# Gated linear attention gating a top-2 mixture of eight experts

A Trainium2 kernel in raw Bass, and a series of changes to it. Each change is traced through the code, then its result is given.

The kernel runs 16 blocks of 512 tokens through a five-stage software pipeline: each call of `phase` handles block n at `at(2)` (load, normalise), n - 1 at `at(1)` (project, route), n - 2 at `at(0)` (expert up-projections, decays), n - 3 at `at(-1)` (states, last experts) and n - 4 at `at(-2)` (output). Each phase has eight slots `e`, and every compute engine walks the same slots in its own queue. TensorE writes eight PSUM banks: four for expert hidden values, two for expert outputs, one for the attention state and `misc_ps`, which several stages share. ScalarE evaluates the table functions and copies PSUM out, VectorE and GpSimd do the arithmetic, and the sync engine issues the loads and stores. Semaphores, most with targets computed from the block number, order producers against consumers and the reuse of buffers.

## The inputs

The reference program's inputs, by name, type and shape:

~~~text
L0_attn_inputs: float32 [32, 256, 128]
L0_attn_Wq: float32 [128, 64]
L0_attn_Wk: float32 [128, 64]
L0_attn_Wg1: float32 [128, 16]
L0_attn_Wg2: float32 [16, 64]
L0_attn_Wv: float32 [128, 128]
L0_attn_Wg: float32 [128, 128]
L0_attn_bg: float32 [128]
L0_attn_Wo: float32 [128, 128]
L0_ffn_router_w: float32 [8, 128]
L0_ffn_w1: float32 [8, 128, 256]
L0_ffn_w2: float32 [8, 256, 128]
~~~

## The kernel

This version passes the check below.

~~~python
from contextlib import ExitStack
import concourse.bass as bass
from concourse import mybir
ALU = mybir.AluOpType
ACT = mybir.ActivationFunctionType
AX_X = mybir.AxisListType.X
F32 = mybir.dt.float32
F16 = mybir.dt.float16
U32 = mybir.dt.uint32
P = 128
TILES = 4
TOK = TILES * P
HEADS, DK, DV = 16, 4, 8
KW = HEADS * DK
SW = HEADS * DK * DV
EXPERTS = 8
FH = 2
GATE_NORM = 16.0
EPS = 1e-5
CQ, CK, CG, CR, CV, CO, CW = 0, 64, 128, 192, 200, 328, 456
def gla_moe_kernel(nc, x, Wq, Wk, Wg1, Wg2, Wv, Wg, bg, Wo, router_w, w1, w2, out):
    blocks = x.shape[0] * x.shape[1] // TOK
    assert blocks % 2 == 0 and blocks >= 8
    xb = x.rearrange("(n s) (c p) d -> n p (s c) d", s=2, p=P)
    ob = out.rearrange("(n s) (c p) d -> n p (s c) d", s=2, p=P)
    with ExitStack() as ctx:
        def sb(name, shape, dt=F32):
            return ctx.enter_context(nc.sbuf_tensor(name, shape, dt))
        def sem(name):
            return ctx.enter_context(nc.semaphore(name))
        def ps(name):
            return ctx.enter_context(nc.psum_tensor(name, [P, 512], F32))
        h_ps = [ps(f"h_ps{i}") for i in range(4)]
        y_ps = [ps(f"y_ps{i}") for i in range(2)]
        state_ps = ps("state_ps")
        misc_ps = ps("misc_ps")
        wall = sb("wall", [P, CW])
        wall_hi, wall_lo = sb("wall_hi", [P, CW], F16), sb("wall_lo", [P, CW], F16)
        w1_raw, w2_raw = sb("w1_raw", [P, EXPERTS, 256]), sb("w2_raw", [P, EXPERTS, FH, P])
        w1_hi, w1_lo = sb("w1_hi", [P, EXPERTS, 256], F16), sb("w1_lo", [P, EXPERTS, 256], F16)
        w2_hi, w2_lo = sb("w2_hi", [P, EXPERTS, FH, P], F16), sb("w2_lo", [P, EXPERTS, FH, P], F16)
        wo = sb("wo", [P, P])
        wg1_in, wg2_in, router_in = sb("wg1_in", [P, 16]), sb("wg2_in", [16, KW]), sb("router_in", [EXPERTS, P])
        wg1_t = sb("wg1_t", [16, P])
        vmean = sb("vmean", [P, HEADS])
        bg_row, ones_row, bias = sb("bg_row", [1, P]), sb("ones_row", [1, P]), sb("bias", [P, P])
        ident, tri, first_half = sb("ident", [P, P]), sb("tri", [P, P]), sb("first_half", [P, P])
        second_half, last_row, decay_sum = sb("second_half", [P, P]), sb("last_row", [P, P]), sb("decay_sum", [P, P])
        expert_no = sb("expert_no", [P, TILES, EXPERTS])
        minus_half = sb("minus_half", [P, TILES * HEADS])
        x_in = [sb(f"x_in{i}", [P, TILES, P]) for i in range(2)]
        x_res = [sb(f"x_res{i}", [P, TILES, P]) for i in range(2)]
        y_out = [sb(f"y_out{i}", [P, TILES, P]) for i in range(2)]
        acc = [sb(f"acc{i}", [P, TILES, P]) for i in range(2)]
        attn = [sb(f"attn{i}", [P, TOK]) for i in range(2)]
        xt_hi = [sb(f"xt_hi{i}", [P, TOK], F16) for i in range(2)]
        xt_lo = [sb(f"xt_lo{i}", [P, TOK], F16) for i in range(2)]
        proj = [sb(f"proj{i}", [P, TILES, CW]) for i in range(2)]
        q_dec, k_dec, carry_dec = sb("q_dec", [P, TILES, KW]), sb("k_dec", [P, TILES, KW]), sb("carry_dec", [P, 2, KW])
        mix = [sb(f"mix{i}", [P, TILES, EXPERTS]) for i in range(2)]
        stats, moments = sb("stats", [P, TILES, 6]), sb("moments", [P, TILES, 2])
        var_eps, rstd = sb("var_eps", [P, TILES]), sb("rstd", [P, TILES])
        xn = sb("xn", [P, TILES, P])
        kg_neg, kg_exp, kg_ln, log_g = (sb(n, [P, TILES, KW]) for n in ("kg_neg", "kg_exp", "kg_ln", "log_g"))
        e_pos, e_neg = sb("e_pos", [P, TILES, KW]), sb("e_neg", [P, TILES, KW])
        top, top_no = sb("top", [P, TILES, 8]), sb("top_no", [P, TILES, 8], U32)
        top_nof, gap, gap_t = sb("top_nof", [P, TILES, 8]), sb("gap", [P, TILES]), sb("gap_t", [P, TILES])
        p1, p2 = sb("p1", [P, TILES]), sb("p2", [P, TILES])
        pick1, pick2 = sb("pick1", [P, TILES, EXPERTS]), sb("pick2", [P, TILES, EXPERTS])
        kv = [sb(f"kv{i}", [P, SW]) for i in range(4)]
        carry = [sb(f"carry{i}", [P, SW]) for i in range(2)]
        qs = [sb(f"qs{i}", [P, SW]) for i in range(2)]
        o, o_sq = sb("o", [P, TILES, P]), sb("o_sq", [P, TILES, P])
        o_var, o_r = sb("o_var", [P, TILES * HEADS]), sb("o_r", [P, TILES * HEADS])
        o_ve, o_ln = sb("o_ve", [P, TILES * HEADS]), sb("o_ln", [P, TILES * HEADS])
        gate_in, gate_t, gate = (sb(n, [P, TILES, P]) for n in ("gate_in", "gate_t", "gate"))
        o_n, go = sb("o_n", [P, TILES, P]), sb("go", [P, TILES, P])
        go_t = sb("go_t", [P, TOK])
        sil_t, fin1, fin2 = (sb(n, [P, TOK]) for n in ("sil_t", "fin1", "fin2"))
        h_act = [[sb(f"h_act{i}{f}", [P, TOK]) for f in range(FH)] for i in range(2)]
        h_hi = [[sb(f"h_hi{i}{f}", [P, TOK], F16) for f in range(FH)] for i in range(4)]
        h_lo = [[sb(f"h_lo{i}{f}", [P, TOK], F16) for f in range(FH)] for i in range(4)]
        w_small, w_moe, consts, ones_made = sem("w_small"), sem("w_moe"), sem("consts"), sem("ones_made")
        wprep, wprep_pe, split_done = sem("wprep"), sem("wprep_pe"), sem("split_done")
        dve_past = sem("dve_past")
        x_loaded = [sem(f"x_loaded{i}") for i in range(2)]
        res_loaded = [sem(f"res_loaded{i}") for i in range(2)]
        stored = [sem(f"stored{i}") for i in range(2)]
        ln_step, rstd_done, xn_done = sem("ln_step"), sem("rstd_done"), sem("xn_done")
        xt_turned, xt_hi_done, xt_lo_done = sem("xt_turned"), sem("xt_hi_done"), sem("xt_lo_done")
        proj_done, proj_copied = sem("proj_done"), sem("proj_copied")
        router_step, gap_done, gap_t_done, mix_done = sem("router_step"), sem("gap_done"), sem("gap_t_done"), sem("mix_done")
        kg_neg_done, kg_exp_done, kg_ln_done, log_g_done = (
            sem("kg_neg_done"), sem("kg_exp_done"), sem("kg_ln_done"), sem("log_g_done"))
        decay_done, e_done, q_done, k_done = sem("decay_done"), sem("e_done"), sem("q_done"), sem("k_done")
        kv_done, state_done, carry_done = sem("kv_done"), sem("state_done"), sem("carry_done")
        qs_done, o_done, o_sq_done, o_var_done, o_ve_done, o_ln_done, o_r_done = (
            sem("qs_done"), sem("o_done"), sem("o_sq_done"), sem("o_var_done"), sem("o_ve_done"), sem("o_ln_done"),
            sem("o_r_done"))
        gate_in_done, gate_t_done, gate_done, o_n_done, go_done = (
            sem("gate_in_done"), sem("gate_t_done"), sem("gate_done"), sem("o_n_done"), sem("go_done"))
        go_turned, go_t_done, wo_done, attn_done = sem("go_turned"), sem("go_t_done"), sem("wo_done"), sem("attn_done")
        up_done, gelu_done = sem("up_done"), sem("gelu_done")
        lo_done = [sem(f"lo_done{f}") for f in range(FH)]
        down_done, added = sem("down_done"), sem("added")
        sil_done, fin1_done, fin2_done, out_done = sem("sil_done"), sem("fin1_done"), sem("fin2_done"), sem("out_done")
        STATE_SLOTS = (0, 2, 4, 5)
        def wait(eng, s, value):
            if not isinstance(value, int) or value > 0:
                eng.wait_ge(s, value)
        def phases(eng, phase):
            def run(pair, k, least, most):
                def at(d):
                    i = k + d
                    return (2 * pair + i, pair + i // 2, i % 2) if least <= d <= most else None
                phase(at)
            run(0, -2, 2, 2)
            run(0, -1, 1, 2)
            run(0, 0, 0, 2)
            run(0, 1, -1, 2)
            run(0, 2, -2, 2)
            with eng.Fori(1, blocks // 2 - 2) as pair:
                run(pair, 1, -2, 2)
                run(pair, 2, -2, 2)
            run(0, blocks - 3, -2, 2)
            run(0, blocks - 2, -2, 1)
            run(0, blocks - 1, -2, 0)
            run(0, blocks, -2, -1)
            run(0, blocks + 1, -2, -2)
        block = ctx.enter_context(nc.Block())
        @block.sync
        def _(sp):
            sp.dma_start(x_in[0][:, :, :], xb[0]).then_inc(x_loaded[0], 16)
            for dst, src in ((wall[:, CQ:CQ + KW], Wq), (wall[:, CK:CK + KW], Wk), (wall[:, CV:CV + P], Wv),
                             (wall[:, CO:CO + P], Wg), (wg1_in[:, :], Wg1), (wg2_in[:, :], Wg2),
                             (router_in[:, :], router_w), (wo[:, :], Wo),
                             (bg_row[:, :], bg.rearrange("(a n) -> a n", a=1))):
                sp.dma_start(dst, src).then_inc(w_small, 16)
            sp.dma_start(w1_raw[:, :, :], w1.rearrange("e d f -> d e f")).then_inc(w_moe, 16)
            sp.dma_start(w2_raw[:, :, :, :], w2.rearrange("e (h p) d -> p e h d", p=P)).then_inc(w_moe, 16)
            def phase(at):
                if at(2) and not (isinstance(at(2)[0], int) and at(2)[0] == 0):
                    n, half, par = at(2)
                    wait(sp, xn_done, n - 1)
                    sp.dma_start(x_in[par][:, :, :], xb[n]).then_inc(x_loaded[par], 16)
                if at(-1):
                    m, mh, mp = at(-1)
                    wait(sp, out_done, m - 1)
                    sp.dma_start(x_res[mp][:, :, :], xb[m]).then_inc(res_loaded[mp], 16)
                if at(-2):
                    b, bh, bp = at(-2)
                    wait(sp, out_done, b + 1)
                    sp.dma_start(ob[b], y_out[bp][:, :, :]).then_inc(stored[bp], 16)
            phases(sp, phase)
            sp.wait_ge(stored[0], 16 * (blocks // 2))
            sp.wait_ge(stored[1], 16 * (blocks // 2))
        @block.gpsimd
        def _(pool):
            pool.memset(ones_row[:, :], 1.0).then_inc(ones_made, 1)
            made = 0
            for m, v in ((ident, 0.0), (tri, 1.0), (first_half, 1.0), (second_half, 1.0), (last_row, 1.0),
                         (carry[0], 0.0), (carry[1], 0.0), (minus_half, -0.5)):
                pool.memset(m[:, :], v).then_inc(consts, 1)
                made += 1
            for e in range(EXPERTS):
                pool.memset(expert_no[:, :, e:e + 1], float(e)).then_inc(consts, 1)
                made += 1
            pool.wait_ge(consts, made)
            for m, op, base, rows, cols, fill in (
                    (ident, ALU.not_equal, 0, 1, -1, 1.0),
                    (tri, ALU.is_ge, 0, -1, 1, 0.0),
                    (first_half, ALU.is_ge, P // 2 - 1, -1, 0, 0.0),
                    (second_half, ALU.is_ge, -(P // 2), 1, 0, 0.0),
                    (last_row, ALU.is_ge, 1 - P, 1, 0, 0.0)):
                pool.affine_select(out=m[:, :], in_=m[:, :], compare_op=op, fill=fill, base=base,
                                   pattern=[[cols, P]], channel_multiplier=rows).then_inc(consts, 1)
            def outer(b, bp, j):
                if j == 0:
                    wait(pool, k_done, b + 1)
                    wait(pool, state_done, 4 * b)
                kk = k_dec[:, j, :].rearrange("p (h k a) -> p h k a", h=HEADS, a=1).broadcast_to([P, HEADS, DK, DV])
                vv = proj[bp][:, j, CV:CV + P].rearrange("p (h a v) -> p h a v", h=HEADS, a=1).broadcast_to([P, HEADS, DK, DV])
                pool.tensor_tensor(kv[j][:, :].rearrange("p (h k v) -> p h k v", h=HEADS, k=DK), kk, vv,
                                   ALU.mult).then_inc(kv_done, 1)
            def low(b, e):
                h = h_act[e % 2][1]
                wait(pool, down_done, 8 * b + e - 3)
                wait(pool, gelu_done, 16 * b + 2 * e + 2)
                pool.tensor_tensor(h_lo[e % 4][1][:, :], h[:, :], h_hi[e % 4][1][:, :],
                                   ALU.subtract).then_inc(lo_done[1], 1)
            def phase(at):
                for e in range(EXPERTS):
                    if at(2) and e == 4:
                        n, half, par = at(2)
                        wait(pool, ln_step, 3 * n + 3)
                        wait(pool, xn_done, n)
                        pool.tensor_tensor(rstd[:, :], var_eps[:, :], minus_half[:, 0:TILES],
                                           ALU.pow).then_inc(rstd_done, 1)
                    if at(0):
                        low(at(0)[0], e)
                    if at(-1) and e < 2:
                        m, mh, mp = at(-1)
                        outer(m, mp, 2 + e)
                    if at(-2) and e == 2:
                        m2, _, bp = at(-2)
                        wait(pool, attn_done, m2 + 1)
                        wait(pool, added, 8 * m2 + 8)
                        wait(pool, fin2_done, m2)
                        pool.tensor_tensor(fin1[:, :], acc[bp][:, :, :].rearrange("p t d -> p (t d)"), attn[bp][:, :],
                                           ALU.mult).then_inc(fin1_done, 1)
                    if at(0) and e == 4:
                        b, bh, bp = at(0)
                        wait(pool, gate_done, b)
                        pool.tensor_tensor(gate_in[:, :, :], proj[bp][:, :, CO:CO + P],
                                           bias[:, :].rearrange("p (a n) -> p a n", a=1).broadcast_to([P, TILES, P]),
                                           ALU.add).then_inc(gate_in_done, 1)
                    if at(0) and e == 6:
                        b, bh, bp = at(0)
                        wait(pool, e_done, 3 * b + 3)
                        wait(pool, qs_done, 4 * b)
                        pool.tensor_tensor(k_dec[:, :, :], proj[bp][:, :, CK:CK + KW], e_neg[:, :, :],
                                           ALU.mult).then_inc(k_done, 1)
                        outer(b, bp, 0)
                        pool.tensor_tensor(q_dec[:, :, :], proj[bp][:, :, CQ:CQ + KW], e_pos[:, :, :],
                                           ALU.mult).then_inc(q_done, 1)
                    if at(0) and e == 7:
                        outer(b, bp, 1)
            phases(pool, phase)
        @block.scalar
        def _(act):
            def gelu(b, e):
                for f in range(FH):
                    wait(act, up_done, 16 * b + 2 * e + f + 1)
                    wait(act, down_done, 8 * b + e - 3)
                    wait(act, lo_done[f], 8 * b + e - 1)
                    act.activation(h_hi[e % 4][f][:, :], h_ps[e % 2 * 2 + f][:, :], ACT.Gelu)
                    act.activation(h_act[e % 2][f][:, :], h_ps[e % 2 * 2 + f][:, :], ACT.Gelu).then_inc(gelu_done, 1)
            def exponentials(m, b, n):
                act.preload_act_table_set("natural_log_exp_and_others")
                if m is not None:
                    wait(act, o_ve_done, m + 1)
                    wait(act, o_r_done, m)
                    act.activation(o_ln[:, :], o_ve[:, :], ACT.Ln).then_inc(o_ln_done, 1)
                if n is not None:
                    wait(act, kg_neg_done, n + 1)
                    wait(act, kg_ln_done, n)
                    act.activation(kg_exp[:, :, :], kg_neg[:, :, :], ACT.Exp).then_inc(kg_exp_done, 1)
                if b is not None:
                    wait(act, decay_done, b + 1)
                    wait(act, q_done, b)
                    wait(act, carry_done, 2 * b)
                    dec = misc_ps[:, 0:TILES * KW].rearrange("p (t k) -> p t k", t=TILES)
                    act.activation(e_neg[:, :, :], dec, ACT.Exp, scale=-1.0 / GATE_NORM).then_inc(e_done, 1)
                    act.activation(e_pos[:, :, :], dec, ACT.Exp, scale=1.0 / GATE_NORM).then_inc(e_done, 1)
                    act.activation(carry_dec[:, :, :],
                                   misc_ps[:, TILES * KW:(TILES + 2) * KW].rearrange("p (s k) -> p s k", s=2),
                                   ACT.Exp, scale=1.0 / GATE_NORM).then_inc(e_done, 1)
                if m is not None:
                    wait(act, o_ln_done, m + 1)
                    wait(act, o_n_done, m)
                    act.activation(o_r[:, :], o_ln[:, :], ACT.Exp, scale=-0.5).then_inc(o_r_done, 1)
                if n is not None:
                    wait(act, kg_exp_done, n + 1)
                    wait(act, log_g_done, n)
                    act.activation(kg_ln[:, :, :], kg_exp[:, :, :], ACT.Ln, bias=1.0).then_inc(kg_ln_done, 1)
            def phase(at):
                for e in range(EXPERTS):
                    if at(0):
                        b = at(0)[0]
                        gelu(b, e)
                        if e == 5:
                            wait(act, gate_in_done, b + 1)
                            wait(act, gate_done, b)
                            act.activation(gate_t[:, :, :], gate_in[:, :, :], ACT.Tanh, scale=0.5).then_inc(gate_t_done, 1)
                    if at(-2):
                        m2, _, bp = at(-2)
                        if e == 0:
                            wait(act, go_turned, m2 + 1)
                            wait(act, wo_done, m2)
                            act.activation(go_t[:, :], misc_ps[:, :], ACT.Copy).then_inc(go_t_done, 1)
                        if e == 1:
                            wait(act, wo_done, m2 + 1)
                            wait(act, fin1_done, m2 - 1)
                            act.activation(attn[bp][:, :], misc_ps[:, :], ACT.Copy).then_inc(attn_done, 1)
                    if at(-1):
                        m, _, mp = at(-1)
                        if e == 3:
                            wait(act, added, 8 * m + 8)
                            wait(act, fin2_done, m)
                            act.activation(sil_t[:, :], acc[mp][:, :, :].rearrange("p t d -> p (t d)"), ACT.Tanh,
                                           scale=0.5).then_inc(sil_done, 1)
                        if e == 5:
                            wait(act, o_done, 4 * m + 4)
                            wait(act, o_var_done, m)
                            act.activation(o_sq[:, :, :], o[:, :, :], ACT.Square).then_inc(o_sq_done, 1)
                    if at(2):
                        n, half, par = at(2)
                        if e == 7:
                            wait(act, xt_turned, n + 1)
                            wait(act, up_done, 16 * (n - 1))
                            wait(act, proj_done, 4 * (n - 1))
                            act.activation(xt_hi[par][:, :], misc_ps[:, :], ACT.Copy).then_inc(xt_hi_done, 1)
                    if at(1):
                        n, half, par = at(1)
                        if e in (2, 3, 4, 5):
                            for j in (e - 2,):
                                wait(act, proj_done, 4 * n + j + 1)
                                if j == 0:
                                    wait(act, gate_in_done, n - 1)
                                    wait(act, kv_done, 4 * (n - 1))
                                    wait(act, mix_done, n - 1)
                                    wait(act, q_done, n - 1)
                                    wait(act, log_g_done, n - 1)
                                act.activation(proj[par][:, j, :], misc_ps[:, 0:CW], ACT.Copy).then_inc(proj_copied, 1)
                        if e == 7:
                            wait(act, gap_done, n + 1)
                            wait(act, router_step, 5 * n - 1)
                            act.activation(gap_t[:, :], gap[:, :], ACT.Tanh, scale=0.5).then_inc(gap_t_done, 1)
                    if e == 6:
                        exponentials(*(at(d)[0] if at(d) else None for d in (-1, 0, 1)))
            phases(act, phase)
        @block.vector
        def _(dve):
            dve.wait_ge(w_small, 16 * 9)
            dve.tensor_reduce(vmean[:, :], wall[:, CV:CV + P].rearrange("p (h v) -> p h v", v=DV), AX_X,
                              ALU.add).then_inc(wprep, 1)
            dve.tensor_scalar(wall[:, CK:CK + KW], wall[:, CK:CK + KW], DK ** -0.5, None, ALU.mult).then_inc(wprep, 1)
            dve.wait_ge(wprep_pe, 1)
            dve.tensor_copy(wg1_t[:, :], misc_ps[0:16, 0:P]).then_inc(wprep, 1)
            dve.tensor_copy(wall[:, CR:CR + EXPERTS], misc_ps[:, P:P + EXPERTS]).then_inc(wprep, 1)
            dve.tensor_copy(bias[:, :], misc_ps[:, 2 * P:3 * P]).then_inc(wprep, 1)
            dve.wait_ge(wprep, 5)
            vv = wall[:, CV:CV + P].rearrange("p (h v) -> p h v", v=DV)
            dve.scalar_tensor_tensor(out=vv, in0=vmean[:, :].rearrange("p (h a) -> p h a", a=1).broadcast_to([P, HEADS, DV]),
                                     scalar=-1.0 / DV, in1=vv, op0=ALU.mult, op1=ALU.add).then_inc(wprep, 1)
            dve.wait_ge(wprep_pe, 2)
            dve.tensor_copy(wall[:, CG:CG + KW], misc_ps[:, 3 * P:3 * P + KW]).then_inc(wprep, 1)
            dve.wait_ge(consts, 16 + 5)
            dve.tensor_tensor(decay_sum[:, :], tri[:, :], first_half[:, :], ALU.subtract).then_inc(wprep, 1)
            dve.wait_ge(wprep, 8)
            dve.tensor_copy(wall_hi[:, :], wall[:, :]).then_inc(wprep, 1)
            dve.wait_ge(wprep, 9)
            dve.tensor_tensor(wall_lo[:, :], wall[:, :], wall_hi[:, :], ALU.subtract).then_inc(split_done, 1)
            def split_moe():
                dve.wait_ge(w_moe, 32)
                dve.tensor_copy(w1_hi[:, :, :], w1_raw[:, :, :]).then_inc(wprep, 1)
                dve.tensor_copy(w2_hi[:, :, :, :], w2_raw[:, :, :, :]).then_inc(wprep, 1)
                dve.wait_ge(wprep, 11)
                dve.tensor_tensor(w1_lo[:, :, :], w1_raw[:, :, :], w1_hi[:, :, :], ALU.subtract).then_inc(split_done, 1)
                dve.tensor_tensor(w2_lo[:, :, :, :], w2_raw[:, :, :, :], w2_hi[:, :, :, :],
                                  ALU.subtract).then_inc(split_done, 1)
            def layer_norm(n, half, par):
                wait(dve, x_loaded[par], 16 * (half + 1))
                wait(dve, ln_step, 3 * n - 1)
                wait(dve, xn_done, n)
                wait(dve, rstd_done, n)
                for j in range(TILES):
                    i = dve.bn_stats(stats[:, j, :], x_in[par][:, j, :])
                i.then_inc(ln_step, 1)
                wait(dve, ln_step, 3 * n + 1)
                dve.sem_inc(dve_past, 1)
                for j in range(TILES):
                    i = dve.bn_aggr(moments[:, j, :], stats[:, j, :])
                i.then_inc(ln_step, 1)
                wait(dve, ln_step, 3 * n + 2)
                dve.tensor_scalar(var_eps[:, :], moments[:, :, 1], EPS, None, ALU.add).then_inc(ln_step, 1)
            def normalise(n, half, par):
                wait(dve, rstd_done, n + 1)
                wait(dve, xt_turned, n)
                for j in range(TILES):
                    i = dve.tensor_scalar(xn[:, j, :], x_in[par][:, j, :], moments[:, j, 0:1], rstd[:, j:j + 1],
                                          ALU.subtract, ALU.mult)
                i.then_inc(xn_done, 1)
            def x_low(n, par):
                wait(dve, xt_hi_done, n + 1)
                dve.tensor_tensor(xt_lo[par][:, :], misc_ps[:, :], xt_hi[par][:, :], ALU.subtract).then_inc(xt_lo_done, 1)
            def negative_abs(n, par):
                wait(dve, proj_copied, 4 * n + 4)
                wait(dve, kg_exp_done, n)
                kg = proj[par][:, :, CG:CG + KW]
                dve.scalar_tensor_tensor(out=kg_neg[:, :, :], in0=kg, scalar=-1.0, in1=kg, op0=ALU.mult,
                                         op1=ALU.min).then_inc(kg_neg_done, 1)
            def router(n, par):
                wait(dve, mix_done, n)
                wait(dve, gap_t_done, n)
                dve.sem_inc(dve_past, 1)
                for j in range(TILES):
                    i = dve.max(top[:, j, :], proj[par][:, j, CR:CR + EXPERTS])
                i.then_inc(router_step, 1)
                wait(dve, router_step, 5 * n + 1)
                dve.tensor_tensor(gap[:, :], top[:, :, 1], top[:, :, 0], ALU.subtract).then_inc(gap_done, 1)
                for j in range(TILES):
                    i = dve.max_index(top_no[:, j, :], top[:, j, :], proj[par][:, j, CR:CR + EXPERTS])
                i.then_inc(router_step, 1)
                wait(dve, router_step, 5 * n + 2)
                dve.tensor_copy(top_nof[:, :, :], top_no[:, :, :]).then_inc(router_step, 1)
                wait(dve, router_step, 5 * n + 3)
                for k, pick in enumerate((pick1, pick2)):
                    i = dve.tensor_tensor(pick[:, :, :], expert_no[:, :, :],
                                          top_nof[:, :, k:k + 1].broadcast_to([P, TILES, EXPERTS]), ALU.is_equal)
            def mix_weights(n, par):
                wait(dve, gap_t_done, n + 1)
                dve.tensor_scalar(p1[:, :], gap_t[:, :], -0.5, 0.5, ALU.mult, ALU.add)
                dve.tensor_scalar(p2[:, :], gap_t[:, :], 0.5, 0.5, ALU.mult, ALU.add).then_inc(router_step, 1)
                wait(dve, router_step, 5 * n + 4)
                for pick, pk in ((pick1, p1), (pick2, p2)):
                    i = dve.tensor_tensor(pick[:, :, :], pick[:, :, :],
                                          pk[:, :].rearrange("p (t a) -> p t a", a=1).broadcast_to([P, TILES, EXPERTS]), ALU.mult)
                i.then_inc(router_step, 1)
                wait(dve, router_step, 5 * n + 5)
                wait(dve, added, 8 * (n - 1))
                dve.tensor_tensor(mix[par][:, :, :], pick1[:, :, :], pick2[:, :, :], ALU.add).then_inc(mix_done, 1)
            def log_gate(n, par):
                wait(dve, kg_ln_done, n + 1)
                wait(dve, decay_done, n)
                dve.scalar_tensor_tensor(out=log_g[:, :, :], in0=proj[par][:, :, CG:CG + KW], scalar=0.0,
                                         in1=kg_ln[:, :, :], op0=ALU.min, op1=ALU.subtract).then_inc(log_g_done, 1)
            def carry_on(b, bp, s):
                wait(dve, state_done, 4 * b + 2 * s + 1)
                wait(dve, state_done, 4 * (b - 1) + 2 * s + 2)
                dd = carry_dec[96:P, s, :].rearrange("p (h k a) -> p h k a", h=HEADS, a=1).broadcast_to([P - 96, HEADS, DK, DV])
                dve.tensor_tensor(carry[s][96:P, :].rearrange("p (h k v) -> p h k v", h=HEADS, k=DK),
                                  state_ps[96:P, :].rearrange("p (h k v) -> p h k v", h=HEADS, k=DK), dd,
                                  ALU.mult).then_inc(carry_done, 1)
            def read_state(b, bp, j):
                wait(dve, o_done, 4 * b + j - 1)
                wait(dve, state_done, 4 * b + j + 1)
                wait(dve, q_done, b + 1)
                qq = q_dec[:, j, :].rearrange("p (h k a) -> p h k a", h=HEADS, a=1).broadcast_to([P, HEADS, DK, DV])
                dve.tensor_tensor(qs[j % 2][:, :].rearrange("p (h k v) -> p h k v", h=HEADS, k=DK),
                                  state_ps[:, :].rearrange("p (h k v) -> p h k v", h=HEADS, k=DK), qq,
                                  ALU.mult).then_inc(qs_done, 1)
            def sum_keys(b, bp, j):
                wait(dve, qs_done, 4 * b + j + 1)
                if j == 0:
                    wait(dve, o_n_done, b)
                dve.tensor_reduce(o[:, j, :].rearrange("p (h v) -> p h v", h=HEADS),
                                  qs[j % 2][:, :].rearrange("p (h k v) -> p h v k", h=HEADS, k=DK), AX_X,
                                  ALU.add).then_inc(o_done, 1)
            def head_var(b):
                wait(dve, o_sq_done, b + 1)
                wait(dve, o_ln_done, b)
                dve.tensor_reduce(o_var[:, :], o_sq[:, :, :].rearrange("p t (h v) -> p (t h) v", v=DV), AX_X,
                                  ALU.add).then_inc(o_var_done, 1)
                wait(dve, o_var_done, b + 1)
                dve.tensor_scalar(o_ve[:, :], o_var[:, :], 4.0 / DV, 4.0 * EPS, ALU.mult,
                                  ALU.add).then_inc(o_ve_done, 1)
            def gate_silu(b):
                wait(dve, gate_t_done, b + 1)
                wait(dve, go_done, b)
                dve.scalar_tensor_tensor(out=gate[:, :, :], in0=gate_t[:, :, :], scalar=1.0, in1=gate_in[:, :, :],
                                         op0=ALU.add, op1=ALU.mult).then_inc(gate_done, 1)
            def gated(b):
                wait(dve, o_r_done, b + 1)
                wait(dve, go_done, b)
                dve.tensor_tensor(o_n[:, :, :].rearrange("p t (h v) -> p (t h) v", v=DV),
                                  o[:, :, :].rearrange("p t (h v) -> p (t h) v", v=DV),
                                  o_r[:, :].rearrange("p (h a) -> p h a", a=1).broadcast_to([P, TILES * HEADS, DV]),
                                  ALU.mult).then_inc(o_n_done, 1)
                wait(dve, o_n_done, b + 1)
                wait(dve, gate_done, b + 1)
                wait(dve, go_turned, b)
                dve.tensor_tensor(go[:, :, :], o_n[:, :, :], gate[:, :, :], ALU.mult).then_inc(go_done, 1)
            def low(b, e):
                wait(dve, down_done, 8 * b + e - 3)
                wait(dve, gelu_done, 16 * b + 2 * e + 1)
                dve.tensor_tensor(h_lo[e % 4][0][:, :], h_act[e % 2][0][:, :], h_hi[e % 4][0][:, :],
                                  ALU.subtract).then_inc(lo_done[0], 1)
            def add_expert(b, bp, e):
                wait(dve, down_done, 8 * b + e + 1)
                if e == 0:
                    wait(dve, mix_done, b + 1)
                    wait(dve, fin1_done, b - 1)
                else:
                    wait(dve, added, 8 * b + e)
                for j in range(TILES):
                    y, w = y_ps[e % 2][:, j * P:(j + 1) * P], mix[bp][:, j, e:e + 1]
                    if e == 0:
                        i = dve.tensor_scalar(acc[bp][:, j, :], y, w, None, ALU.mult)
                    else:
                        i = dve.scalar_tensor_tensor(out=acc[bp][:, j, :], in0=y, scalar=w, in1=acc[bp][:, j, :],
                                                     op0=ALU.mult, op1=ALU.add)
                i.then_inc(added, 1)
            def finish(b, bh, bp):
                wait(dve, fin1_done, b + 1)
                wait(dve, sil_done, b + 1)
                wait(dve, out_done, b)
                dve.scalar_tensor_tensor(out=fin2[:, :], in0=sil_t[:, :], scalar=1.0, in1=fin1[:, :], op0=ALU.add,
                                         op1=ALU.mult).then_inc(fin2_done, 1)
                wait(dve, fin2_done, b + 1)
                wait(dve, res_loaded[bp], 16 * (bh + 1))
                wait(dve, stored[bp], 16 * bh)
                dve.scalar_tensor_tensor(out=y_out[bp][:, :, :].rearrange("p t d -> p (t d)"), in0=fin2[:, :],
                                         scalar=0.5, in1=x_res[bp][:, :, :].rearrange("p t d -> p (t d)"),
                                         op0=ALU.mult, op1=ALU.add).then_inc(out_done, 1)
            def phase(at):
                for e in range(EXPERTS):
                    if at(1) and e == 6:
                        negative_abs(at(1)[0], at(1)[2])
                    if at(0):
                        low(at(0)[0], e)
                    if at(0) and e >= 4:
                        add_expert(at(0)[0], at(0)[2], e - 4)
                    if at(-1) and e < 4:
                        add_expert(at(-1)[0], at(-1)[2], EXPERTS - 4 + e)
                    if at(2) and e == 3:
                        layer_norm(*at(2))
                    if at(2) and e == 6:
                        normalise(*at(2))
                    if at(-2) and e == 2:
                        finish(*at(-2))
                    if at(1):
                        n, half, par = at(1)
                        if e == 0:
                            x_low(n, par)
                        if e == 6:
                            router(n, par)
                        if e == 7:
                            log_gate(n, par)
                            mix_weights(n, par)
                        if e == 4 and not at(0):
                            split_moe()
                    if at(-1):
                        m, mh, mp = at(-1)
                        for j, slot in enumerate(STATE_SLOTS):
                            if e == slot:
                                if j % 2 == 0:
                                    carry_on(m, mp, j // 2)
                                read_state(m, mp, j)
                                sum_keys(m, mp, j)
                        if e == 1:
                            gate_silu(m)
                        if e == 6:
                            head_var(m)
                        if e == 7:
                            gated(m)
            phases(dve, phase)
        @block.tensor
        def _(pe):
            pe.wait_ge(consts, 16 + 5)
            pe.wait_ge(ones_made, 1)
            pe.wait_ge(w_small, 16 * 9)
            pe.transpose(misc_ps[0:16, 0:P], wg1_in[:, :], ident[:, :])
            pe.transpose(misc_ps[:, P:P + EXPERTS], router_in[:, :], ident[0:EXPERTS, 0:EXPERTS])
            pe.matmul(misc_ps[:, 2 * P:3 * P], ones_row[:, :], bg_row[:, :], start=True, stop=True).then_inc(wprep_pe, 1)
            pe.wait_ge(wprep, 5)
            pe.matmul(misc_ps[:, 3 * P:3 * P + KW], wg1_t[:, :], wg2_in[:, :], start=True, stop=True).then_inc(wprep_pe, 1)
            pe.wait_ge(split_done, 1)
            def three(dst, a_hi, a_lo, b_hi, b_lo, start=True, stop=True):
                pe.matmul(dst, a_hi, b_hi, start=start, stop=False)
                pe.matmul(dst, a_hi, b_lo, start=False, stop=False)
                return pe.matmul(dst, a_lo, b_hi, start=False, stop=stop)
            def up(b, bp, e):
                if e == 0:
                    wait(pe, xt_lo_done, b + 1)
                    if isinstance(b, int) and b == 0:
                        pe.wait_ge(split_done, 3)
                for f in range(FH):
                    wait(pe, gelu_done, 16 * b + 2 * e + f - 3)
                    c = slice(f * P, (f + 1) * P)
                    three(h_ps[e % 2 * 2 + f][:, :], w1_hi[:, e, c], w1_lo[:, e, c], xt_hi[bp][:, :],
                          xt_lo[bp][:, :]).then_inc(up_done, 1)
            def down(b, e):
                wait(pe, lo_done[0], 8 * b + e + 1)
                wait(pe, lo_done[1], 8 * b + e + 1)
                wait(pe, added, 8 * b + e - 1)
                for j in range(TILES):
                    c = slice(j * P, (j + 1) * P)
                    for f in range(FH):
                        i = three(y_ps[e % 2][:, c], h_hi[e % 4][f][:, c], h_lo[e % 4][f][:, c], w2_hi[:, e, f, :],
                                  w2_lo[:, e, f, :], start=(f == 0), stop=(f == FH - 1))
                i.then_inc(down_done, 1)
            def project(n, par, j):
                if j == 0:
                    wait(pe, xt_lo_done, n + 1)
                    wait(pe, attn_done, n - 2)
                else:
                    wait(pe, proj_copied, 4 * n + j)
                c = slice(j * P, (j + 1) * P)
                three(misc_ps[:, 0:CW], xt_hi[par][:, c], xt_lo[par][:, c], wall_hi[:, :],
                      wall_lo[:, :]).then_inc(proj_done, 1)
            def states(b, j):
                wait(pe, kv_done, 4 * b + j + 1)
                wait(pe, qs_done, 4 * b + j)
                if j % 2 == 0:
                    pe.matmul(state_ps[:, :], tri[:, :], kv[j][:, :], start=True, stop=True).then_inc(state_done, 1)
                else:
                    wait(pe, carry_done, 2 * b + j // 2 + 1)
                    pe.matmul(state_ps[:, :], tri[:, :], kv[j][:, :], start=True, stop=False)
                    pe.matmul(state_ps[:, :], last_row[:, :], carry[j // 2][:, :], start=False,
                              stop=True).then_inc(state_done, 1)
            def decay(b, last):
                wait(pe, log_g_done, b + 1)
                if last:
                    wait(pe, attn_done, b - 1)
                else:
                    wait(pe, proj_copied, 4 * b + 8)
                pe.matmul(misc_ps[:, 0:TILES * KW], decay_sum[:, :],
                          log_g[:, :, :].rearrange("p t k -> p (t k)"), start=True, stop=True)
                dst = misc_ps[:, TILES * KW:(TILES + 2) * KW].rearrange("p (s k) -> p s k", s=2)
                pe.matmul(dst, second_half[:, :], log_g[:, 0:TILES:2, :], start=True, stop=False)
                pe.matmul(dst, first_half[:, :], log_g[:, 1:TILES:2, :], start=False,
                          stop=True).then_inc(decay_done, 1)
            def phase(at):
                for e in range(EXPERTS):
                    if at(0):
                        b = at(0)[0]
                        up(b, at(0)[2], e)
                        if e == 6:
                            decay(b, not at(1))
                    if at(2) and e == 7:
                        n, half, par = at(2)
                        wait(pe, xn_done, n + 1)
                        wait(pe, e_done, 3 * (n - 1))
                        if isinstance(n, int) and n == 1:
                            wait(pe, proj_copied, 4)
                        for j in range(TILES):
                            i = pe.transpose(misc_ps[:, j * P:(j + 1) * P], xn[:, j, :], ident[:, :])
                        i.then_inc(xt_turned, 1)
                    if at(-2):
                        m2 = at(-2)[0]
                        if e == 0:
                            wait(pe, go_done, m2 + 1)
                            if at(1):
                                wait(pe, xt_lo_done, m2 + 4)
                            elif at(-1):
                                wait(pe, e_done, 3 * (m2 + 2))
                            else:
                                wait(pe, attn_done, m2)
                            for j in range(TILES):
                                i = pe.transpose(misc_ps[:, j * P:(j + 1) * P], go[:, j, :], ident[:, :])
                            i.then_inc(go_turned, 1)
                        if e == 1:
                            wait(pe, go_t_done, m2 + 1)
                            for j in range(TILES):
                                c = slice(j * P, (j + 1) * P)
                                i = pe.matmul(misc_ps[:, c], go_t[:, c], wo[:, :], start=True, stop=True)
                            i.then_inc(wo_done, 1)
                    if at(1) and e in (2, 3, 4, 5):
                        project(at(1)[0], at(1)[2], e - 2)
                    if at(0) and e >= 3:
                        down(b, e - 3)
                    if at(-1) and e < 3:
                        down(at(-1)[0], EXPERTS - 3 + e)
                    if at(-1) and e in STATE_SLOTS:
                        states(at(-1)[0], STATE_SLOTS.index(e))
            phases(pe, phase)
_INS = ['L0_attn_inputs', 'L0_attn_Wq', 'L0_attn_Wk', 'L0_attn_Wg1', 'L0_attn_Wg2', 'L0_attn_Wv', 'L0_attn_Wg',
        'L0_attn_bg', 'L0_attn_Wo', 'L0_ffn_router_w', 'L0_ffn_w1', 'L0_ffn_w2']
_OUTS = [((32, 256, 128), 'float32')]
def kernel(**inputs):
    import numpy as _np
    import concourse.bacc as _bacc
    from concourse import mybir as _mybir
    from concourse.bass_utils import run_bass_kernel_spmd as _run
    nc = _bacc.Bacc("TRN2", target_bir_lowering=False, num_devices=1)
    arrays, args = {}, []
    for name in _INS:
        a = _np.ascontiguousarray(inputs[name])
        arrays[f"in_{name}_dram"] = a
        args.append(nc.dram_tensor(f"in_{name}_dram", a.shape, _mybir.dt.from_np(a.dtype), kind="ExternalInput").ap())
    for i, (shape, dtype) in enumerate(_OUTS):
        dt = _mybir.dt.from_np(_np.dtype(dtype))
        args.append(nc.dram_tensor(f"out_{i}_dram", shape, dt, kind="ExternalOutput").ap())
    gla_moe_kernel(nc, *args)
    r = _run(nc, [arrays], core_ids=[0])
    got = tuple(r.results[0][f"out_{i}_dram"] for i in range(len(_OUTS)))
    return got[0]
~~~

## The check

Each version is built for the chip and then run in the instruction-level simulator with its race detector on. The run must end, and the outputs must be finite and agree with the reference within bounds. A version can fail by a data race (a PSUM bank conflict among them), a semaphore race, a deadlock, NaN or inf, wrong values, a read of memory that it has not written, or a refusal by the build. The simulator fills memory that was never written with NaN and refuses most reads of bytes that still belong to an earlier tile.

## Change 1, to the kernel above

~~~diff
--- before.py
+++ after.py
@@ -530,10 +530,17 @@
                                 sum_keys(m, mp, j)
                         if e == 1:
                             gate_silu(m)
-                        if e == 6:
-                            head_var(m)
                         if e == 7:
                             gated(m)
+                    if at(1):
+                        n, half, par = at(1)
+                        if e == 6:
+                            router(n, par)
+                        if e == 7:
+                            log_gate(n, par)
+                            mix_weights(n, par)
+                        if e == 4 and not at(0):
+                            split_moe()
             phases(dve, phase)
         @block.tensor
         def _(pe):
~~~

The change adds, after the `at(-1)` block in the vector `phase`, a second `at(1)` block calling `router`, `log_gate`, `mix_weights` and `split_moe`, and drops the `head_var(m)` call. Two things are to be checked: whether `o_ve_done` still reaches the `m + 1` for which `exponentials` waits, and whether `router_step`, `mix_done` and `log_g_done` advance per block by the amounts their waits assume.

`o_ve_done` is raised by the `tensor_scalar` in `head_var`, and the diff takes away its call. The count stays 0, while `exponentials` waits for `m + 1` = 1 at slot 6 of `run(0, 1, -1, 2)`. With both `at(1)` blocks, one block raises `router_step` by 10, `mix_done` by 2 and `log_g_done` by 2, against waits that count 5, 1 and 1. That starts at slot 6 of `run(0, -1, 1, 2)`.

Slot 4 of that run comes before both. `at(0)` is None and `at(1)` is block 0, so each `at(1)` block calls `split_moe`. The first call writes `w1_hi`, waits for `wprep` at 11, and reads `w1_hi` in the `w1_lo` subtraction, which raises `split_done`.

The second call waits with `dve.wait_ge(w_moe, 32)`, already met, and writes `w1_hi` again. The Trainium skill's page "VectorE: DVE Perf Modes" says the drain between Vector instructions is no data fence, so this write is unordered against that read. The copy stores the same values from an unchanged `w1_raw`, so a chip would keep the right bytes; the race detector's rule is broken.

Verdict: it fails with a data race.

Result: the version failed with a data race.

~~~text
RaceCondition: Single-core race (core 0)
WRITE(w1_hi) without proper synchronization with prior op READ(w1_hi) which is DVE instruction #36, but this WRITE is only synchronized with DVE instructions through #35.
Prior Instruction I-1903 : DVE TensorTensor wait:S[wprep]>=11 out=[dt.float16@w1_lo_set:[[2048, 128], [1, 2048]]] in=[dt.float32@w1_raw_set:[[2048, 128], [1, 2048]], dt.float16@w1_hi_set:[[2048, 128], [1, 2048]]] op=AluOpType.subtract  update:S[split_done]++1
Current Instruction I-1906 : DVE TensorCopy wait:S[w_moe]>=32 out=[dt.float16@w1_hi_set:[[2048, 128], [1, 2048]]] in=[dt.float32@w1_raw_set:[[2048, 128], [1, 2048]]]  update:S[wprep]++1
~~~

## Change 2, to the kernel above

~~~diff
--- before.py
+++ after.py
@@ -606,8 +606,12 @@
                     if at(0):
                         b = at(0)[0]
                         up(b, at(0)[2], e)
-                        if e == 6:
-                            decay(b, not at(1))
+                    if at(0) and e >= 3:
+                        down(b, e - 3)
+                    if at(-1) and e < 3:
+                        down(at(-1)[0], EXPERTS - 3 + e)
+                    if at(0) and e == 6:
+                        decay(b, not at(1))
                     if at(2) and e == 7:
                         n, half, par = at(2)
                         wait(pe, xn_done, n + 1)
~~~

The change inserts the two `down` calls directly after `up` in the tensor `phase`, keeps the later pair, and places `decay` after the inserted calls. Two things are to be checked: whether `down_done` rises exactly once per expert as the waits in `add_expert`, `gelu` and `low` assume, and whether every write of `y_ps[e % 2]` is ordered against the reads in `add_expert`.

`down` ends with `i.then_inc(down_done, 1)`. Two calls per expert give 2 increments per expert and 16 per block. For block 15, expert 4, `add_expert` waits for 8 * 15 + 4 + 1 = 125, while blocks 0 to 14 alone give 240. The `down_done` waits in `add_expert`, `gelu` and `low` no longer cover the second call.

While `at(0)` exists another chain orders the reads of `y_ps`. `add_expert(b, e - 4)` follows `low(b, e)`, which needs `gelu(b, e)`, which needs `up(b, e)`, queued behind both calls of `down(b, e - 4)`. The Trainium skill's page "TensorE: Matmul & The Clock Gate" says matmuls complete in program order. At slot 0, `low(b, 0)` does the same for `add_expert(b - 1, 4)`.

`run(0, blocks, -2, -1)` has no `at(0)`, hence no `low`. VectorE's last knowledge of TensorE is the first half of `up(15, 7)`. Behind that stand 3 matmuls of the second half and two 24-matmul calls of `down(15, 4)`. `add_expert(15, 4)` reads `y_ps[0]` unordered against the second call's writes to that bank, which can be a PSUM collision on a chip too.

Verdict: it fails with a data race.

Result: the version failed with a data race.

~~~text
PsumBankConflict: PSUM bank conflict (core 0): DVE READ(y_ps0) and the earlier PE WRITE(y_ps0) both use PSUM bank 4, partitions 0-31, and nothing orders them: the earlier instruction is PE instruction #7278 and engine DVE is only synchronized with PE instructions through #7227. Two engines may not access one 2048-byte PSUM bank within the same 32-partition quadrant at the same time, reads included and whether or not their bytes overlap (here partitions 0-127 on PE and 0-127 on DVE): the bank is one single-ported RAM per partition and the hardware does not arbitrate. On trn2 the NEFF runs to completion and NRT reports TRAINIUM_NC_ERROR_TYPE_PSUM_COLLISION (NRT_EXEC_COMPLETED_WITH_ERR, code 1004), a colliding read can return corrupted data and a colliding Activation or DVE write is mostly dropped; measured for every pairing of a PE write, an Activation read or write and a DVE read or write in one block, clean across quadrants and across banks. Order the two with a semaphore wait, or put them on different banks. (neuron-cc's scheduler fences such pairs, in a pass concourse does not run; Tile serializes the accesses to each PSUM bank.)
[cut]
~~~

## Change 3, to the kernel above

~~~diff
--- before.py
+++ after.py
@@ -266,12 +266,7 @@
             def phase(at):
                 for e in range(EXPERTS):
                     if at(0):
-                        b = at(0)[0]
-                        gelu(b, e)
-                        if e == 5:
-                            wait(act, gate_in_done, b + 1)
-                            wait(act, gate_done, b)
-                            act.activation(gate_t[:, :, :], gate_in[:, :, :], ACT.Tanh, scale=0.5).then_inc(gate_t_done, 1)
+                        gelu(at(0)[0], e)
                     if at(-2):
                         m2, _, bp = at(-2)
                         if e == 0:
@@ -293,6 +288,10 @@
                             wait(act, o_done, 4 * m + 4)
                             wait(act, o_var_done, m)
                             act.activation(o_sq[:, :, :], o[:, :, :], ACT.Square).then_inc(o_sq_done, 1)
+                        if e == 4:
+                            wait(act, gate_in_done, m + 1)
+                            wait(act, gate_done, m)
+                            act.activation(gate_t[:, :, :], gate_in[:, :, :], ACT.Tanh, scale=0.5).then_inc(gate_t_done, 1)
                     if at(2):
                         n, half, par = at(2)
                         if e == 7:
@@ -383,7 +382,6 @@
             def router(n, par):
                 wait(dve, mix_done, n)
                 wait(dve, gap_t_done, n)
-                dve.sem_inc(dve_past, 1)
                 for j in range(TILES):
                     i = dve.max(top[:, j, :], proj[par][:, j, CR:CR + EXPERTS])
                 i.then_inc(router_step, 1)
@@ -528,10 +526,9 @@
                                     carry_on(m, mp, j // 2)
                                 read_state(m, mp, j)
                                 sum_keys(m, mp, j)
-                        if e == 1:
-                            gate_silu(m)
                         if e == 6:
                             head_var(m)
+                            gate_silu(m)
                         if e == 7:
                             gated(m)
             phases(dve, phase)
~~~

The change moves the `gate_t` activation to the `at(-1)` block at slot 4, moves `gate_silu` to slot 6 after `head_var`, and removes `dve.sem_inc(dve_past, 1)` from `router`. Two things are to be checked: whether Pool's `gate_done` wait before rewriting `gate_in` at slot 4 can always be met, and whether the remaining waits in `router` order its writes of `top` after earlier reads.

Pool's slot 4 addition waits for `gate_done` at `b`, which `gate_silu(m)` with m = b - 1 gives at VectorE slot 6 of the same run. Pool has by then issued `rstd`, `outer(m, mp, 2)`, `outer(m, mp, 3)` and `low(b, 0)` to `low(b, 4)`. Up to slot 6 VectorE asks for `rstd_done`, for states fed by those `outer` calls, and for `gelu_done` at 16 * b + 13. ScalarE's `gelu(b, 5)` before it asks for `lo_done[1]` at 8 * b + 4, given by `low(b, 3)`. The `gate_t` activation asks for `gate_in_done` at `m + 1` and `gate_done` at `m`, both from the run before. So `gate_silu(m)` runs with Pool parked, and through `gate_t_done` it also covers ScalarE's read of `gate_in`.

`top` is read for block n - 1 by the `gap` subtraction and by `max_index`. The subtraction raises `gap_done`, ScalarE waits for it, and `router` waits for `gap_t_done` at `n`. `max_index` raises `router_step` to 5 * (n - 1) + 2, which VectorE awaited before writing `top_nof`. `dve_past` is only incremented, so removing an increment removes no order.

Verdict: it passes the check.

Result: the version passed the check.

## Change 4, on top of change 3

~~~diff
--- before.py
+++ after.py
@@ -208,10 +208,9 @@
                         wait(pool, fin2_done, m2)
                         pool.tensor_tensor(fin1[:, :], acc[bp][:, :, :].rearrange("p t d -> p (t d)"), attn[bp][:, :],
                                            ALU.mult).then_inc(fin1_done, 1)
-                    if at(0) and e == 4:
-                        b, bh, bp = at(0)
-                        wait(pool, gate_done, b)
-                        pool.tensor_tensor(gate_in[:, :, :], proj[bp][:, :, CO:CO + P],
+                    if at(-1) and e == 3:
+                        wait(pool, gate_done, m)
+                        pool.tensor_tensor(gate_in[:, :, :], proj[mp][:, :, CO:CO + P],
                                            bias[:, :].rearrange("p (a n) -> p a n", a=1).broadcast_to([P, TILES, P]),
                                            ALU.add).then_inc(gate_in_done, 1)
                     if at(0) and e == 6:
@@ -382,6 +381,7 @@
             def router(n, par):
                 wait(dve, mix_done, n)
                 wait(dve, gap_t_done, n)
+                dve.sem_inc(dve_past, 1)
                 for j in range(TILES):
                     i = dve.max(top[:, j, :], proj[par][:, j, CR:CR + EXPERTS])
                 i.then_inc(router_step, 1)
~~~

The change moves Pool's `gate_in` addition from the `at(0)` block at slot 4 to the `at(-1)` block at slot 3, and restores `dve.sem_inc(dve_past, 1)` in `router`. Two things are to be checked: whether ScalarE's `gate_in_done` wait before copying into `proj` can be met while Pool runs `low` first, and whether `m` and `mp` name the `at(-1)` block at slot 3.

In `run(0, 1, -1, 2)` m is 0, b is 1 and n is 2. ScalarE at slot 2 issues `gelu(1, 2)` and then, before copying tile 0 into `proj`, waits for `gate_in_done` at `n - 1` = 1. In the version it starts from, the addition for block 0 stood in the run before. Now it stands at Pool slot 3 of this run, so the count is 0.

Pool's slot 3 calls `low(at(0)[0], e)` first. `low(1, 3)` waits for `gelu_done` at 16 + 6 + 2 = 24, and after `gelu(1, 2)` the count is 16 + 6 = 22. The two missing increments belong to `gelu(1, 3)`, which ScalarE holds at slot 3 behind the parked copy. The copy waits for the addition, the addition for `low(1, 3)`, `low(1, 3)` for `gelu(1, 3)`, and `gelu(1, 3)` for the copy.

`m` and `mp` are set at slots 0 and 1 under `at(-1) and e < 2`, so at slot 3 they name block 0 and buffer 0, correctly; `gate_done` at 0 needs no wait. TensorE stops as well: `project` for tile 1 needs `proj_copied` at 9 and finds 8. All three engines stay parked.

Verdict: it deadlocks.

Result: the version deadlocked.

~~~text
DeadlockException: Deadlock detected!
simulate(): machine quiescent with 14 timeline(s) still parked — deadlock:
  Core 0: ACT waits for PL, PL waits for ACT.
  The program has branches, so an instruction said to be still to come may never run.
  Core 0: ACT is stuck at I-775 (EventSemaphore, just before kernel.py:312): gate_in_done (Sem144) is 0 and must be >= 1. PL I-223 (TensorTensor, kernel.py:213) would add 1, but comes 1 instruction after I-222, where PL is stuck; 7 more instructions would add to it.
  Core 0: PL is stuck at I-222 (TensorTensor, kernel.py:189): gelu_done (Sem154) is 22 and must be >= 24. ACT I-782 (Activation, kernel.py:236) would add 1, but comes 5 instructions after I-775, where ACT is stuck; 105 more instructions would add to it.
[cut]
~~~

## Change 5, to the kernel above

~~~diff
--- before.py
+++ after.py
@@ -265,6 +265,11 @@
                     act.activation(kg_ln[:, :, :], kg_exp[:, :, :], ACT.Ln, bias=1.0).then_inc(kg_ln_done, 1)
             def phase(at):
                 for e in range(EXPERTS):
+                    if at(-1) and e == 6:
+                        m = at(-1)[0]
+                        wait(act, o_done, 4 * m + 4)
+                        wait(act, o_var_done, m)
+                        act.activation(o_sq[:, :, :], o[:, :, :], ACT.Square).then_inc(o_sq_done, 1)
                     if at(0):
                         b = at(0)[0]
                         gelu(b, e)
@@ -289,10 +294,6 @@
                             wait(act, fin2_done, m)
                             act.activation(sil_t[:, :], acc[mp][:, :, :].rearrange("p t d -> p (t d)"), ACT.Tanh,
                                            scale=0.5).then_inc(sil_done, 1)
-                        if e == 5:
-                            wait(act, o_done, 4 * m + 4)
-                            wait(act, o_var_done, m)
-                            act.activation(o_sq[:, :, :], o[:, :, :], ACT.Square).then_inc(o_sq_done, 1)
                     if at(2):
                         n, half, par = at(2)
                         if e == 7:
@@ -505,7 +506,7 @@
                         add_expert(at(-1)[0], at(-1)[2], EXPERTS - 4 + e)
                     if at(2) and e == 3:
                         layer_norm(*at(2))
-                    if at(2) and e == 6:
+                    if at(2) and e == 5:
                         normalise(*at(2))
                     if at(-2) and e == 2:
                         finish(*at(-2))
@@ -606,8 +607,12 @@
                     if at(0):
                         b = at(0)[0]
                         up(b, at(0)[2], e)
-                        if e == 6:
-                            decay(b, not at(1))
+                    if at(0) and e >= 3:
+                        down(b, e - 3)
+                    if at(-1) and e < 3:
+                        down(at(-1)[0], EXPERTS - 3 + e)
+                    if at(0) and e == 6:
+                        decay(b, not at(1))
                     if at(2) and e == 7:
                         n, half, par = at(2)
                         wait(pe, xn_done, n + 1)
@@ -638,10 +643,6 @@
                             i.then_inc(wo_done, 1)
                     if at(1) and e in (2, 3, 4, 5):
                         project(at(1)[0], at(1)[2], e - 2)
-                    if at(0) and e >= 3:
-                        down(b, e - 3)
-                    if at(-1) and e < 3:
-                        down(at(-1)[0], EXPERTS - 3 + e)
                     if at(-1) and e in STATE_SLOTS:
                         states(at(-1)[0], STATE_SLOTS.index(e))
             phases(pe, phase)
~~~

The change moves the `o_sq` activation ahead of `gelu` at slot 6, `normalise` to slot 5, and the `down` calls directly after `up`, with `decay` behind them. Two things are to be checked: whether `o_done` can reach `4 * m + 4` without the `gelu(b, 6)` queued behind that wait, and whether the `lo_done` and `added` waits in `down` can be met before the later TensorE work.

`o_done` reaches `4 * m + 4` with `sum_keys(m, mp, 3)` at VectorE slot 5. Before it in that slot stand `low(b, 5)`, needing `gelu_done` at 16 * b + 11 from `gelu(b, 5)`; `add_expert` for expert 1; and `normalise`, whose `rstd_done` Pool raises at the head of slot 4. `read_state` for tile 3 needs `states(m, 3)`, at TensorE slot 5. None of these needs `gelu(b, 6)`, so the `o_sq` wait is met with that call still queued.

At slot e, `down` waits for both `lo_done` counts at 8 * b + e - 2, given by the `low` calls of slot e - 3, and for `added` at 8 * b + e - 4, given by VectorE at slot e - 1; a slot number below 0 lies in the run before. That `add_expert` needs the `down` of slot e - 2. The `low` ahead of it needs `up` of slot e - 1, and ScalarE reaches that `gelu` after copying what `project` wrote at slot e - 2. All of this TensorE work is queued ahead of slot e's `down`. `decay`, `project` and the transposes now behind it supply none of its waits, so it proceeds.

Verdict: it passes the check.

Result: the version passed the check.

## Change 6, on top of change 5

~~~diff
--- before.py
+++ after.py
@@ -498,8 +498,12 @@
                 for e in range(EXPERTS):
                     if at(1) and e == 6:
                         negative_abs(at(1)[0], at(1)[2])
+                    if at(-1) and e == 6:
+                        head_var(at(-1)[0])
                     if at(0):
                         low(at(0)[0], e)
+                    if at(1) and e == 0:
+                        x_low(at(1)[0], at(1)[2])
                     if at(0) and e >= 4:
                         add_expert(at(0)[0], at(0)[2], e - 4)
                     if at(-1) and e < 4:
@@ -531,10 +535,17 @@
                                 sum_keys(m, mp, j)
                         if e == 1:
                             gate_silu(m)
-                        if e == 6:
-                            head_var(m)
                         if e == 7:
                             gated(m)
+                    if at(1):
+                        n, half, par = at(1)
+                        if e == 6:
+                            router(n, par)
+                        if e == 7:
+                            log_gate(n, par)
+                            mix_weights(n, par)
+                        if e == 4 and not at(0):
+                            split_moe()
             phases(dve, phase)
         @block.tensor
         def _(pe):
~~~

The change moves `head_var` ahead of `low`, adds an `x_low` call after `low`, and adds a second `at(1)` block after the `at(-1)` block, leaving the existing one in place. Two things are to be checked: whether every `x_low` read of `misc_ps` ends before `project` overwrites it, and whether `router_step` and `mix_done` advance per block as their waits assume.

At slot 0 of `run(0, -1, 1, 2)`, `at(1)` is block 0, and `at(0)` and `at(-1)` are None. The added line calls `x_low` for block 0, and the kept `at(1)` block calls it again, next on VectorE's queue. Both subtractions wait for `xt_hi_done` at 1, which the second finds already met. Both write `xt_lo[0]`. The Trainium skill's page "VectorE: DVE Perf Modes" says an instruction that is not held starts before the earlier one has finished, so the second write is unordered against the first.

The first subtraction raises `xt_lo_done` to 1, all that `project` for tile 0 awaits before writing `misc_ps`, which the second subtraction still reads. That fault could harm a chip. The pair of writes is met first, since the second subtraction follows directly on VectorE, while `project` stands on TensorE behind that increment.

`router` and `mix_weights` also run twice per block, raising `router_step` by 10 and `mix_done` by 2 against waits of 5 and 1 per block. Those calls begin at slot 6, so the run has already stopped on `xt_lo[0]`.

Verdict: it fails with a data race.

Result: the version failed with a data race.

~~~text
RaceCondition: Single-core race (core 0)
WRITE(xt_lo0) without proper synchronization with prior op WRITE(xt_lo0) which is DVE instruction #24, but this WRITE is only synchronized with DVE instructions through #23.
Prior Instruction I-1882 : DVE TensorTensor wait:S[xt_hi_done]>=1 out=[dt.float16@xt_lo0_set:[[512, 128], [1, 512]]] in=[dt.float32@misc_ps_set:[[512, 128], [1, 512]], dt.float16@xt_hi0_set:[[512, 128], [1, 512]]] op=AluOpType.subtract  update:S[xt_lo_done]++1
Current Instruction I-1884 : DVE TensorTensor wait:S[xt_hi_done]>=1 out=[dt.float16@xt_lo0_set:[[512, 128], [1, 512]]] in=[dt.float32@misc_ps_set:[[512, 128], [1, 512]], dt.float16@xt_hi0_set:[[512, 128], [1, 512]]] op=AluOpType.subtract  update:S[xt_lo_done]++1
~~~

## Change 7, on top of change 5

~~~diff
--- before.py
+++ after.py
@@ -498,29 +498,22 @@
                 for e in range(EXPERTS):
                     if at(1) and e == 6:
                         negative_abs(at(1)[0], at(1)[2])
+                    if at(-1) and e == 6:
+                        head_var(at(-1)[0])
                     if at(0):
                         low(at(0)[0], e)
+                    if at(1) and e == 0:
+                        x_low(at(1)[0], at(1)[2])
                     if at(0) and e >= 4:
                         add_expert(at(0)[0], at(0)[2], e - 4)
                     if at(-1) and e < 4:
                         add_expert(at(-1)[0], at(-1)[2], EXPERTS - 4 + e)
                     if at(2) and e == 3:
                         layer_norm(*at(2))
-                    if at(2) and e == 5:
+                    if at(2) and e == 6:
                         normalise(*at(2))
                     if at(-2) and e == 2:
                         finish(*at(-2))
-                    if at(1):
-                        n, half, par = at(1)
-                        if e == 0:
-                            x_low(n, par)
-                        if e == 6:
-                            router(n, par)
-                        if e == 7:
-                            log_gate(n, par)
-                            mix_weights(n, par)
-                        if e == 4 and not at(0):
-                            split_moe()
                     if at(-1):
                         m, mh, mp = at(-1)
                         for j, slot in enumerate(STATE_SLOTS):
@@ -531,10 +524,17 @@
                                 sum_keys(m, mp, j)
                         if e == 1:
                             gate_silu(m)
-                        if e == 6:
-                            head_var(m)
                         if e == 7:
                             gated(m)
+                    if at(1):
+                        n, half, par = at(1)
+                        if e == 6:
+                            router(n, par)
+                        if e == 7:
+                            log_gate(n, par)
+                            mix_weights(n, par)
+                        if e == 4 and not at(0):
+                            split_moe()
             phases(dve, phase)
         @block.tensor
         def _(pe):
~~~

The change moves `head_var` ahead of `low`, `x_low` ahead of `add_expert`, `normalise` to slot 6, and the rest of the vector `at(1)` block behind the `at(-1)` block. Two things are to be checked: whether `o_sq_done` can reach `m + 1` before `low(b, 6)` runs, and whether `o_r_done` can reach `m + 1` for `gated` before `log_gate` and `mix_weights` run.

`head_var(m)` waits for `o_sq_done` at `m + 1`. ScalarE issues `o_sq` at slot 6 ahead of `gelu(b, 6)`, behind `o_done` at `4 * m + 4`, which `sum_keys` for tile 3 gives at VectorE slot 5. ScalarE's slot 5 asks for `lo_done` at 8 * b + 4, `gate_in_done` at `b + 1` from Pool slot 4, and `project` for tile 3 at TensorE slot 5. `low(b, 6)` raises `lo_done[0]` to 8 * b + 7, a count none of these needs, so `head_var` passes ahead of it.

`gated(m)` waits for `o_r_done` at `m + 1`, raised in `exponentials` at ScalarE slot 6. Before `o_r` stand `o_ln`, fed by `head_var`; `kg_exp`, fed by `negative_abs` at the head of slot 6; and three exponentials behind `decay_done` at `b + 1`. `decay(b, ...)` asks for `log_g_done` at `b + 1`, raised in the run before, since this run's `log_gate` gives `b + 2`. `carry_done` at 2 * b comes from slots 0 and 4. `mix_done` at `n + 1`, which this run's `mix_weights` gives, is asked for nowhere in that chain, so `gated` completes before `log_gate` and `mix_weights`. `x_low` and `router` each keep one call per block.

Verdict: it passes the check.

Result: the version passed the check.
